# A change to a kernel

A Trainium2 kernel in raw Bass. Each change is traced through the code before it is run; then its result is given, and at the end why.

## The inputs

From the reference program:

~~~python
kernel_name = 'mk_xattn_seq_d2_seqx_r8_13e8ea'
~~~

The reference program's inputs, by name, type and shape:

~~~text
x: float32 [4, 256, 256]
ctx_2048: float32 [4, 512, 256]
mask_Bx1xSxS2_ff0: float32 [4, 1, 256, 512]
mask_BxS2_bf1: bool [4, 512]
L0_xattn_Wq: float32 [256, 256]
L0_xattn_bq: float32 [256]
L0_xattn_Wk: float32 [256, 64]
L0_xattn_bk: float32 [64]
L0_xattn_Wv: float32 [256, 64]
L0_xattn_bv: float32 [64]
L0_xattn_Wo: float32 [256, 256]
L0_xattn_bo: float32 [256]
L0_xattn_gamma: float32 [256]
L0_xattn_beta: float32 [256]
L1_xattn_ln1_w: float32 [256]
L1_xattn_ln1_b: float32 [256]
L1_xattn_q_w: float32 [256, 256]
L1_xattn_q_b: float32 [256]
L1_xattn_k_w: float32 [256, 256]
L1_xattn_k_b: float32 [256]
L1_xattn_v_w: float32 [256, 256]
L1_xattn_v_b: float32 [256]
L1_xattn_cproj_w: float32 [256, 256]
L1_xattn_cproj_b: float32 [256]
L1_xattn_ln2_w: float32 [256]
L1_xattn_ln2_b: float32 [256]
L1_xattn_fc_w: float32 [256, 1024]
L1_xattn_fc_b: float32 [1024]
L1_xattn_proj_w: float32 [1024, 256]
L1_xattn_proj_b: float32 [256]
~~~

## The kernel

This version passes the check below. Parts that the changes do not touch are left out, as marked.

~~~python
from contextlib import ExitStack
import numpy as np
import concourse.bass as bass
from concourse import mybir
ALU = mybir.AluOpType
ACT = mybir.ActivationFunctionType
AX = mybir.AxisListType
F32 = mybir.dt.float32
BF16 = mybir.dt.bfloat16
I32 = mybir.dt.int32
U8 = mybir.dt.uint8
B, LQ, LK, D = 4, 256, 512, 256
P = 128
QT, KT, C = LQ // P, LK // P, D // P
INNER = 4 * D
FT = INNER // P
HD = (8, 16)
NH = (32, 16)
NG = (8, 16)
KF = tuple(g * d for g, d in zip(NG, HD))
UH = 8
NU = tuple(h // UH for h in NH)
STEPS = 4
# ... lines 24 to 29 stand in the diff
PAIRS = len(Q_PART)
PROD = tuple(PAIRS * d for d in HD)
M_ROW = 96
MASK_ROW = M_ROW + 3
HALVES, HALF = 2, 64
UG = NG[0] // HALVES
GH = NH[0] // NG[0]
H_ROWS = PROD[0]
# ... lines 38 to 43 stand in the diff
UNITS = [(0, b, u) for b in range(B) for u in range(NU[0])] + [(1, b, u) for b in range(B) for u in range(NU[1])]
L1_FIRST = B * NU[0]
# ... lines 46 to 83 stand in the diff
    return [(n, b) for s, n, b in OPS if s == t and (names is None or n in names)]
COL = {}
# ... lines 86 to 89 left out
ROW = {n: i for i, n in enumerate(("bo", "gamma", "beta", "cb", "pb"))}
def build(nc, xT, x, ctxT, mask, keymask, keymaskT, Wq0, Wk0, Wv, Wo0, Wq1, Wk1, Wc1, fcw, pjw, cols, rows, eye, out):
    with ExitStack() as ctx:
        def sb(name, shape, dt=F32):
            return ctx.enter_context(nc.sbuf_tensor(name, shape, dt))
# ... lines 95 to 101 stand in the diff
        wk1 = sb("wk1", [P, C, D])
        wc1 = sb("wc1", [P, C, D])
        wmlp = sb("wmlp", [P, C * INNER + FT * D])
        wfc = wmlp[:, 0:C * INNER].rearrange("p (c n) -> p c n", c=C)
        wpj = wmlp[:, C * INNER:].rearrange("p (f n) -> p f n", f=FT)
        mk = wmlp[:, 0:B * QT * LK].rearrange("p (t k) -> p t k", k=LK)
        col = sb("col", [P, NCOL])
        row = sb("row", [P, len(ROW), D])
        ident = sb("ident", [P, P])
        identb = sb("identb", [P, P], BF16)
        colq = sb("colq", [P, 2, C])
        c0 = sb("c0", [P, 2, D])
# ... lines 114 to 134 stand in the diff
        mx = sb("mx", [P, 2, 2 * UH])
        mres = sb("mres", [P, 2, 2 * UH])
# ... lines 137 to 142 left out
        fT = sb("fT", [P, C, LQ])
# ... lines 144 to 146 left out
        res = sb("res", [P, B, QT, D])
        h1 = h0
        st6 = sb("st6", [P, QT, 6])
        mv = sb("mv", [P, 3, QT, 2])
        ve = sb("ve", [P, 3, QT])
        rstd = sb("rstd", [P, 3, QT])
        g = sb("g", [P, FT, LQ])
        bvb = g[:, 0:2, :].rearrange("p l (c m) -> p l c m", c=C)
        y = z
        sc = [ctx.enter_context(nc.psum_tensor(f"sc{i}", [P, LK], F32)) for i in range(SR)]
        stb = [ctx.enter_context(nc.psum_tensor(f"st{i}", [P, LK], F32)) for i in range(TR)]
        outp = ctx.enter_context(nc.psum_tensor("outp", [P, LK], F32))
        misc = [ctx.enter_context(nc.psum_tensor(f"misc{i}", [P, LK], F32)) for i in range(2)]
# ... lines 160 to 181 stand in the diff
            layer = UNITS[k // (2 * UH)][0]
            c = k % (2 * UH)
# ... lines 184 to 190 stand in the diff
        s_pinit = sem("pool_setup_step")
        s_kmr = sem("keymask_row_ready")
        s_dinit = sem("dve_setup_done")
# ... lines 194 to 200 stand in the diff
        s_mf = [sem(f"misc_full{i}") for i in range(2)]
        s_me = [sem(f"misc_read{i}") for i in range(2)]
        s_pt = sem("parts_ready")
# ... lines 204 to 210 stand in the diff
        s_st1 = [sem(f"stack1_in{i}") for i in range(CS)]
        s_sf = sem("scores_full")
        s_sr = sem("scores_reduced")
        s_tf = sem("shifted_full")
# ... lines 215 to 227 left out
        s_out = sem("out_written")
        def full(eng, n, b):
            bank, i = PLACE[n, b]
            eng.wait_ge(s_mf[bank], i + 1)
            return misc[bank]
        def take(eng, n, b):
            bank, i = PLACE[n, b]
            if i > 0:
                eng.wait_ge(s_me[bank], i)
            return misc[bank]
        def filled(ins, n, b):
            ins.then_inc(s_mf[PLACE[n, b][0]], 1)
        def freed(ins, n, b):
            return ins.then_inc(s_me[PLACE[n, b][0]], 1)
        def emptied(eng, b, *names):
            for n in names:
                bank, i = PLACE[n, b]
                eng.wait_ge(s_me[bank], i + 1)
        class Chain:
            def __init__(self, s):
                self.s, self.k = s, 0
            def link(self, eng, ins):
                ins.then_inc(self.s, 1)
                self.k += 1
                eng.wait_ge(self.s, self.k)
        def await_(eng, s, value):
# ... lines 254 to 268 stand in the diff
                eng.wait_ge(s_pt0, i + 1)
            else:
# ... lines 271 to 277 stand in the diff
            chain.link(eng, eng.tensor_copy(p3[:, 1], a))
            eng.tensor_tensor(p3[:, 2], a, p3[:, 1], ALU.subtract).then_inc(s_pt0 if i < FIRST else s_pt, 1)
# ... lines 280 to 282 left out
        def rowb(n):
            return row[:, ROW[n]:ROW[n] + 1, :].to_broadcast([P, QT, D])
        block = ctx.enter_context(nc.Block())
# ... lines 286 to 292 stand in the diff
                sp.dma_start(xs[:], x[b:b + 1].rearrange("o (t p) d -> p (o t) d", p=P)).then_inc(s_x, 16)
            def write(i):
                _, n, b = SPLITS[i]
                layer = int(n[1])
                d = HD[layer]
                if n[0] == "k":
                    dst, part_of, width = kd[layer], K_PART, LK
                    h0_, nh = (0, NG[0]) if layer == 0 else (int(n[-1]) * 8, 8)
                else:
                    dst, part_of, width = qd[layer], Q_PART, LQ
                    h0_, nh = 0, P // d
                parts_made(sp, i)
# ... lines 305 to 335 stand in the diff
                sp.dma_start(queries1(n)[0:R], qd[1][b:b + 1, 0:R, u * UH:(u + 1) * UH, :]
                             .rearrange("o r h t -> (o r) h t")).then_inc(s, 16)
            def max_rows(n):
                layer, b, u = UNITS[n]
                emptied(sp, n, "m")
                if layer == 1:
                    sp.wait_ge(s_sf, (n + 1) * STEPS * BANKS)
                    sp.dma_start(queries1(n)[M_ROW:M_ROW + 3], mrows[:, n % 2, :]).then_inc(s_mi[n % 2], 16)
                    return
# ... lines 345 to 351 stand in the diff
                sp.wait_ge(s_dinit, 1)
                sp.wait_ge(s_kmr, 1)
                sp.dma_start(kd[1][:, M_ROW:MASK_ROW].rearrange("b r h t -> (r h) b t"),
                             ones[0:n1].unsqueeze(1).to_broadcast([n1, B, LK])).then_inc(s_rows, 16)
                sp.dma_start(kd[1][:, MASK_ROW:MASK_ROW + 1].rearrange("b r h t -> b (r h) t"),
                             kmrow[:].unsqueeze(1).to_broadcast([B, NG[1], LK])).then_inc(s_rows, 16)
                sp.dma_start(qd[1][:, M_ROW:MASK_ROW].rearrange("b r h t -> (r h) b t"),
                             zeros[0:n1].unsqueeze(1).to_broadcast([n1, B, LQ])).then_inc(s_rows, 16)
                sp.dma_start(qd[1][:, MASK_ROW:MASK_ROW + 1].rearrange("b r h t -> (r h) b t"),
# ... lines 361 to 398 stand in the diff
                        read0(b, 0, UG, s_st0[b % 2])
                for n in range(L1_FIRST, len(UNITS)):
# ... lines 401 to 429 stand in the diff
            for l, n in enumerate(("bq0", "bq1")):
                k = COL[n][0]
                last = pool.tensor_scalar(colq[:, l, :], col[:, k:k + C], SCALE[l], None, ALU.mult)
            last.then_inc(s_const, 1)
            def masks():
                pool.wait_ge(s_km, 32)
                setup.link(pool, pool.tensor_scalar(kmcol[:], kmcol8[:], FAR, -FAR, ALU.mult, ALU.add))
                pool.tensor_scalar(kmrow[:], kmrow8[:], FAR, -FAR, ALU.mult,
                                   ALU.add).then_inc(s_kmr, 1)
# ... lines 439 to 444 left out
            def split_maxima(n):
                layer, s = UNITS[n][0], n % 2
                pool.wait_ge(s_sr, (n + 1) * STEPS * BANKS)
                if n > 1:
                    emptied(pool, n - 2, "m")
                hs = HALVES if layer == 0 else 1
                p3 = mparts[:, s, :].rearrange("p (s i c) -> p i s c", s=hs, i=3)
                m, a = (t[:, s, :].rearrange("p (s c) -> p s c", s=hs) for t in (mx, mres))
                chain.link(pool, pool.tensor_copy(p3[:, 0], m))
                chain.link(pool, pool.tensor_tensor(a, m, p3[:, 0], ALU.subtract))
                chain.link(pool, pool.tensor_copy(p3[:, 1], a))
                pool.tensor_tensor(p3[:, 2], a, p3[:, 1], ALU.subtract).then_inc(s_mp, 1)
            def inv_std(b, i):
                pool.wait_ge(s_mv, NORM[i, b] + 1)
                chain.link(pool, pool.tensor_scalar(ve[:, i, :], mv[:, i, :, 1], EPS[i], None, ALU.add))
                pool.tensor_tensor(rstd[:, i, :], ve[:, i, :], halfm[:], ALU.pow).then_inc(s_rs, 1)
            def add_bias(b):
# ... lines 462 to 479 stand in the diff
                        inv_std(b, 2)
                        emptied(pool, b, "w1")
                        pool.tensor_tensor(res[:, b], h1[:], row[:, ROW["pb"]:ROW["pb"] + 1, :].to_broadcast([P, QT, D]),
                                           ALU.add).then_inc(s_h1r, 1)
                for n, b in ops_at(k - LN_AT[0], ("w0",)):
                    pool.wait_ge(s_z0, b + 1)
                    chain.link(pool, pool.tensor_tensor(h0[:], z[:], rowb("gamma"), ALU.mult))
                    pool.tensor_tensor(x1[:], h0[:], rowb("beta"), ALU.add).then_inc(s_x1, 1)
                    pool.wait_ge(s_x1, b + 1)
                    pool.tensor_tensor(res[:, b], x1[:], c0[:, 1:2, :].to_broadcast([P, QT, D]),
# ... lines 490 to 497 stand in the diff
                    add_bias(b)
        @block.vector
        def _(dve):
            chain = Chain(s_dve)
# ... lines 502 to 508 stand in the diff
                m = full(dve, "flag", 0)
                freed(dve.tensor_reduce(flag[:], m[0:1, 0:P], AX.X, ALU.max), "flag", 0)
            def biases():
                m = full(dve, "c0", 0)
                for l, n in enumerate(("bo", "cb")):
                    ins = dve.tensor_tensor(c0[:, l, :], m[:, l * D:(l + 1) * D], row[:, ROW[n], :], ALU.add)
# ... lines 515 to 524 left out
            def normalise(n):
# ... lines 526 to 541 left out
                for h in range(2):
                    ins = dve.tensor_tensor(a[:, h], v[:, h, :, :, 0:d],
# ... lines 544 to 562 left out
            for t in range(-1, END):
                if 0 <= t < ALL * BANKS:
                    maxima(t)
                for n, b in ops_at(t):
# ... lines 567 to 579 left out
                    if n == "w1":
                        m = full(dve, n, b)
                        dve.wait_ge(s_x1r, B)
                        await_(dve, s_h1r, b)
                        freed(dve.tensor_tensor(flat(h1[:]), m[:], flat(res[:, b]), ALU.add), n, b)
                        emptied(dve, b, n)
# ... lines 586 to 595 stand in the diff
                            full(dve, "y1", b - 1)
# ... lines 597 to 603 stand in the diff
                    moments(b, 1, x1)
                for n, b in ops_at(t - LN_AT[2], ("w0",)):
                    centre(b, 1, x1).then_inc(s_z, 1)
        @block.scalar
# ... lines 608 to 616 stand in the diff
            act.dma_start(kmrow8[:], keymask).then_inc(s_km, 16)
            def exp(k):
                s, x = k // BANKS, k % BANKS
                layer, b, _ = UNITS[s // STEPS]
                kt, j = s % STEPS, BANK_ORDER[layer][x]
                act.wait_ge(s_tf, k + 1)
                if x == 0:
                    await_(act, s_pv, s - 2)
# ... lines 625 to 631 left out
            def take_values(b, t):
                m = full(act, f"v{t}", b)
                act.copy(vs[0][:, b, t, :, 0:HD[0]], m[:, 0:KF[0]].rearrange("p (g d) -> p g d", d=HD[0]))
                ins = act.copy(vs[1][:, b, t, :, 0:HD[1]],
                               m[:, KF[0]:KF[0] + KF[1]].rearrange("p (g d) -> p g d", d=HD[1]))
                freed(ins, f"v{t}", b)
# ... lines 638 to 648 stand in the diff
                        for c in range(C):
# ... lines 650 to 668 left out
            for t in range(-1, END):
# ... lines 670 to 675 left out
                for n, b in ops_at(t):
# ... lines 677 to 689 left out
                    if n[0] == "f" and n != "flag":
# ... lines 691 to 694 left out
                                                 bias=c1("fcb", 2 * i + k))
# ... lines 696 to 705 stand in the diff
                if s % STEPS == 0 and i == 0:
                    if layer == 1:
                        pe.wait_ge(s_st1[slot1(n)], 32 * ((n - L1_FIRST) // CS + 1))
# ... lines 709 to 714 left out
                await_(pe, s_sr, k - SR + 1)
# ... lines 716 to 722 stand in the diff
                ins = pe.matmul(sc[k % SR][:], left, right, start=True, stop=not more)
# ... lines 724 to 726 left out
            def shifted(s, x, add_mask):
# ... lines 728 to 733 left out
                bank = stb[k % TR]
                await_(pe, s_ex, k - TR + 1)
                more = add_mask and layer == 0
                if layer == 0:
# ... lines 738 to 744 stand in the diff
                    for i in range(2):
# ... lines 746 to 755 left out
            def values(s):
                n, kt = s // STEPS, s % STEPS
                layer, b, u = UNITS[n]
                w = HD[layer] + 1
                if n == 0 and kt == 0:
                    pe.wait_ge(s_dinit, 1)
                if kt == 0:
                    await_(pe, s_oe, n)
                    if u == 0 and layer == 0:
                        emptied(pe, b, *(f"v{t}" for t in range(KT)))
                pe.wait_ge(s_ex, (s + 1) * BANKS)
                for j in range(BANKS):
                    to = outp[VW * j:VW * j + w, :]
                    if layer == 0:
                        gs = j // 2 * UG + u
                        ins = pe.matmul(to, vs[0][:, b, kt, gs, :], pt[:, s % 3, j, :], start=kt == 0, stop=kt == KT - 1)
                    else:
                        for i in range(2):
                            ins = pe.matmul(to[:, i * LQ:(i + 1) * LQ], vs[1][:, b, kt, u * UH + 2 * j + i, :],
                                            pt[:, s % 3, j, i * LQ:(i + 1) * LQ],
                                            start=kt == 0 and i == 0, stop=kt == KT - 1, skip_group_check=True)
                ins.then_inc(s_pv, 1)
            def turn(m, src):
                for c in range(C):
# ... lines 780 to 821 stand in the diff
                    pe.wait_ge(s_mp, b + 1)
# ... lines 823 to 827 left out
                elif n in ("a0", "a1"):
                    layer = int(n[1])
                    first = b * NU[layer] + layer * L1_FIRST
# ... lines 831 to 878 stand in the diff
                attention(True)
# ... lines 880 to 916 left out
~~~

## The check

Each version is built for the chip and then run in the instruction-level simulator with its race detector on. The run must end, and the outputs must be finite and agree with the reference within bounds. A version can fail by a data race, a semaphore race, a deadlock, NaN or inf, wrong values, a read of memory that it has not written, or a refusal by the build. The simulator fills memory that was never written with NaN and refuses most reads of bytes that still belong to an earlier tile.

## Change 1, to the kernel above

~~~diff
--- before.py
+++ after.py
@@ -24,6 +24,7 @@
 BANKS = 4
 SR, TR = 3, 2
 LAG = 8
+PR = 3
 VW = 32
 Q_PART = (0, 0, 0, 1, 1, 2)
 K_PART = (0, 1, 2, 0, 1, 0)
@@ -38,6 +39,7 @@
 HM_ROWS = PROD[0] + 3
 BANK_ORDER = ((0, 2, 1, 3), (0, 1, 2, 3))
 CS = 4
+WIDE = UH * (LK + LQ)
 SCALE = tuple(float(d) ** -0.5 for d in HD)
 FAR = float(2.0 ** 127)
 EPS = (1e-6, 1e-5, 1e-5)
@@ -46,38 +48,116 @@
 BATCH_STEPS = NU[0] * STEPS
 ALL = len(UNITS) * STEPS
 LB = LAG * BANKS
-NEW = {"k0": 10, "q0": 19, "v0": 19, "v1": 20, "v2": 20, "v3": 26, "k1_0": 54, "k1_1": 66}
-SECOND = 4
-BIAS_AT = 37
-WHEN = {"m": 8, "o": LB + 9}
-TAIL = ({"a0": LB + 9, "w0": LB + 10, "y1": LB + 22, "q1": LB + 26},
-        {"a1": LB + 10, "w1": LB + 13, "y2": LB + 18,
-         "f0": LB + 20, "f1": LB + 20, "f2": LB + 22, "f3": LB + 22,
-         "p0": LB + 24, "p1": LB + 26, "p2": LB + 29, "p3": LB + 32})
-PV_AT = 3
-EV_AT = 3
+SLOTS = ALL * BANKS
+UNIT_SLOTS = STEPS * BANKS
+BATCH_SLOTS = BATCH_STEPS * BANKS
+L1_SLOT = L1_FIRST * UNIT_SLOTS
+PV_AT = 1
+EV_AT = 2
+EVACUATE = [(STEPS * n + STEPS - 1 + LAG + 1) * BANKS + EV_AT for n in range(len(UNITS))]
+LAST_PV = EVACUATE[-1]
 LN_AT = (2, 7, 10)
+MAX_AT = 3
 WRITE_AT = 6
-def timeline():
-    ops = [(-1, n, 0) for n in ("k0", "q0", "v0", "v1", "v2", "v3", "k1_0", "k1_1", "flag")]
-    ops.append((BIAS_AT, "c0", 0))
-    for b in range(1, B):
-        ops += [((b - 1) * BATCH_STEPS * BANKS + t + (SECOND if b == 1 and n[:2] != "k1" else 0), n, b) for n, t in NEW.items()]
-    last = [(STEPS * n + STEPS - 1) * BANKS for n in range(len(UNITS))]
-    for n, t in enumerate(last):
-        ops += [(t + at, name, n) for name, at in WHEN.items()]
+PARTS = {"k0": 4, "q0": 4, "v": 2, "k1": 4, "q1": 4, "c0": 4, "a": 1, "y": 1, "w": 4, "f": 4, "p": 8, "m": 1, "o": 1, "flag": 1}
+def parts_of(n):
+    return PARTS[n] if n in PARTS else PARTS[n[:2]] if n[:2] in PARTS else PARTS[n[0]]
+def schedule():
+    used, pieces, order = {}, {}, []
+    small = [(UNIT_SLOTS * (n + 1) + MAX_AT, "m", n) for n in range(len(UNITS))]
+    small += [(EVACUATE[n] + 5, "o", n) for n in range(len(UNITS))]
+    small.sort()
+    large = [(n, b) for b in range(B) for n in ("k0", "q0", "v0", "v1", "v2", "v3", "k1_0", "k1_1")]
     for b in range(B):
-        for layer in range(2):
-            t = last[layer * L1_FIRST + (b + 1) * NU[layer] - 1]
-            ops += [(t + at, name, b) for name, at in TAIL[layer].items()]
-    return sorted(ops, key=lambda o: o[0])
-OPS = timeline()
+        large += [(n, b) for n in ("a0", "w0", "y1", "q1", "a1", "w1", "y2", "f0", "f1", "f2", "f3", "p0", "p1")]
+    large.append(("c0", 0))
+    first = [(n, 0) for n in ("k0", "q0", "v0", "v1", "v2", "v3")] + [("flag", 0)]
+    for op in first:
+        order.append(op)
+        pieces.setdefault(-1, []).extend((*op, a) for a in range(parts_of(op[0])))
+        used[op] = -1
+    large = [op for op in large if op not in first]
+    def ready(n, b):
+        last = {0: (b + 1) * NU[0] - 1, 1: L1_FIRST + (b + 1) * NU[1] - 1}
+        after = {"k0": lambda: [(("k1_1", b - 2), 14)] if b > 1 else [],
+                 "q0": lambda: [(("q0", b - 1), 12)], "v": lambda: [(("k0", b), 0)], "k1": lambda: [(("k0", b), 0)],
+                 "a0": lambda: [(("o", last[0]), 2)], "w0": lambda: [(("a0", b), 1)],
+                 "y1": lambda: [(("w0", b), LN_AT[2] + 2)], "q1": lambda: [(("y1", b), 1)],
+                 "a1": lambda: [(("o", last[1]), 2)], "w1": lambda: [(("a1", b), 1)],
+                 "y2": lambda: [(("w1", b), LN_AT[0] + 3)], "f": lambda: [(("y2", b), 1)],
+                 "p": lambda: [(("f3", b), 1)], "c0": lambda: []}
+        key = n if n in after else n[:2] if n[:2] in after else n[0]
+        at = {"k0": BATCH_SLOTS * (b - 1) + 4, "q0": BATCH_SLOTS * (b - 1) + 8, "v": BATCH_SLOTS * (b - 1) + 16,
+              "k1": BATCH_SLOTS * b + 20, "c0": 40}.get(key, 0)
+        for op, d in after[key]():
+            if op not in used:
+                return None
+            at = max(at, used[op] + d)
+        return at
+    def due(n, b):
+        key = n if n in ("k0", "q0", "c0") else n[:2] if n[:2] == "k1" else n[0]
+        return {"k0": BATCH_SLOTS * b - 44, "q0": BATCH_SLOTS * b - 36, "v": BATCH_SLOTS * b + 16, "c0": 80,
+                "k1": BATCH_SLOTS * b + 56 if b < B - 1 else L1_SLOT + 56}.get(key, (ready(n, b) or 0) + 16)
+    bank_of, bank_free, last_bank, now = {}, [0, 0], (len(first) - 1) % 2, None
+    for i, op in enumerate(first):
+        bank_of[op] = i % 2
+    def start(op, busy):
+        nonlocal last_bank
+        bank = 1 - last_bank if busy is None else 1 - bank_of[busy]
+        bank_of[op], last_bank = bank, bank
+        order.append(op)
+    def finish(op, k):
+        used[op] = k + 1
+        bank_free[bank_of[op]] = k + 3
+    k = 0
+    while small or large or now:
+        row = pieces.setdefault(k, [])
+        while small and small[0][0] <= k:
+            _, n, b = small.pop(0)
+            start((n, b), now and now[0])
+            row.append((n, b, 0))
+            finish((n, b), k)
+        over = k > LAST_PV
+        credit = 1 if over else 0 if k % BANKS == PV_AT and k >= LB else 1 if k < L1_SLOT + LB else 2
+        while credit > 0:
+            if now is None:
+                can = [(due(*op), i, op) for i, op in enumerate(large) if ready(*op) is not None and ready(*op) <= k]
+                if not can or bank_free[1 - last_bank] > k and not over:
+                    break
+                op = min(can)[2]
+                large.remove(op)
+                start(op, None)
+                now = [op, 0]
+            op, a = now
+            row.append((*op, a))
+            now[1] += 1
+            credit -= 0 if over else 1
+            if now[1] == parts_of(op[0]):
+                finish(op, k)
+                now = None
+                if over:
+                    break
+        k += 1
+    for b in range(B):
+        for i in (0, 2):
+            used[f"f{i}", b] = used[f"f{i + 1}", b] if used[f"f{i}", b] <= LAST_PV else used[f"f{i}", b]
+    end = k + 2
+    seq, place = [0, 0], {}
+    for op in order:
+        place[op] = (bank_of[op], seq[bank_of[op]])
+        seq[bank_of[op]] += 1
+    rank = {op: i for i, op in enumerate(order)}
+    ops = sorted(((k, *op) for op, k in used.items()), key=lambda o: (o[0], rank[o[1], o[2]]))
+    return ops, place, pieces, end
+OPS, PLACE, PIECES, END = schedule()
 AT = {(n, b): t for t, n, b in OPS}
-PLACE = {(n, b): (i % 2, i // 2) for i, (_, n, b) in enumerate(OPS)}
-END = max(AT.values()) + 1
-EVACUATE = [(STEPS * n + STEPS - 1 + LAG + 1) * BANKS + EV_AT for n in range(len(UNITS))]
 SPLITS = [(AT[n, b], n, b) for _, n, b in OPS if n in ("k0", "q0", "k1_0", "k1_1", "q1")]
 SPLIT = {(n, b): i for i, (_, n, b) in enumerate(SPLITS)}
+def split_at(i):
+    at = SPLITS[i][0]
+    return at if at < 0 else UNIT_SLOTS * -(-at // UNIT_SLOTS)
+def write_at(i):
+    return max(split_at(i) + WRITE_AT + 4 * (i > 0 and split_at(i) == split_at(i - 1)), SPLITS[i][0])
 def halves(i):
     return C if SPLITS[i][1][0] == "q" else 1
 def ops_at(t, names=None):
@@ -95,7 +175,7 @@
         def sem(name):
             return ctx.enter_context(nc.semaphore(name))
         wq0 = sb("wq0", [P, C, D])
-        wk0 = sb("wk0", [P, C, KF[0]])
+        wk0 = sb("wk0", [P, (C + 1) * KF[0]])
         wv = sb("wv", [P, C, KF[0] + KF[1]])
         wo0 = sb("wo0", [P, C, D])
         wq1 = sb("wq1", [P, C, D])
@@ -114,21 +194,19 @@
         halfm = sb("halfm", [P, QT])
         ones = sb("ones", [P, LK], BF16)
         zeros = sb("zeros", [P, LQ], BF16)
-        stacks = sb("stacks", [P, 2, UH * LK + UH * LQ], BF16)
         mabs = sb("mabs", [P, 1])
         flag = sb("flag", [1, 1])
         kmrow8 = sb("kmrow8", [B, LK], U8)
         kmrow = sb("kmrow", [B, LK], BF16)
         kmcol8 = sb("kmcol8", [P, B * KT], U8)
         kmcol = sb("kmcol", [P, B * KT])
-        cxT = sb("cxT", [P, C, LK])
+        cxT = sb("cxT", [P, 2, C, LK])
         xTs = sb("xTs", [P, C, LQ])
         xs = sb("xs", [P, QT, D])
         xr = xs
-        pf = sb("pf", [P, 2, LK])
-        parts = sb("parts", [P, 2, 3, LK], BF16)
-        ks0 = sb("ks0", [P, 2, UG, LK], BF16)
-        qs0 = sb("qs0", [P, 2, UG * GH, LQ], BF16)
+        pf = sb("pf", [P, PR, LK])
+        parts = sb("parts", [P, PR, 3, LK], BF16)
+        stack0 = sb("stack0", [P, 2, WIDE], BF16)
         ks1 = sb("ks1", [P, 2, UH, LK], BF16)
         qs1 = sb("qs1", [P, 2, UH, LQ], BF16)
         vs = (sb("vs0", [P, B, KT, NG[0], HD[0] + 1]), sb("vs1", [P, B, KT, NG[1], HD[1] + 1]))
@@ -160,22 +238,22 @@
         D_ROWS = (H_ROWS, MASK_ROW + 1)
         kd = tuple(nc.dram_tensor(f"kd{l}", [B, D_ROWS[l], NG[l], LK], BF16).ap() for l in range(2))
         qd = tuple(nc.dram_tensor(f"qd{l}", [B, D_ROWS[l], NH[l], LQ], BF16).ap() for l in range(2))
-        WIDE = UH * LK + UH * LQ
-        spare = stacks[:].rearrange("p s w -> p (s w)")
+        def keys0(b):
+            return stack0[:, b % 2, 0:UG * LK].rearrange("p (u k) -> p u k", u=UG)
+        def queries0(b):
+            return stack0[:, b % 2, UG * LK:WIDE].rearrange("p (h q) -> p h q", q=LQ)
         def slot1(n):
             return (n - L1_FIRST) % CS
         def queries1(n):
             s = slot1(n)
             if s < 2:
                 return qs1[:, s]
-            o = (s - 2) * WIDE + UH * LK
-            return spare[:, o:o + UH * LQ].rearrange("p (h t) -> p h t", h=UH)
+            return stack0[:, s - 2, UH * LK:WIDE].rearrange("p (h t) -> p h t", h=UH)
         def keys1(n):
             s = slot1(n)
             if s < 2:
                 return ks1[:, s]
-            o = (s - 2) * WIDE
-            return spare[:, o:o + UH * LK].rearrange("p (h t) -> p h t", h=UH)
+            return stack0[:, s - 2, 0:UH * LK].rearrange("p (h t) -> p h t", h=UH)
         def half_rows(half, rows):
             return slice(half * HALF, half * HALF + rows)
         def score_place(k):
@@ -184,7 +262,7 @@
             half = 1 - c % HALVES if layer == 0 else 0
             h, t = divmod(c // HALVES, QT) if layer == 0 else divmod(c, QT)
             return half, h, t
-        W_COUNT = (4, 1, 1, 3, 1, 2)
+        W_COUNT = (3, 1, 1, 3, 1, 2, 1)
         s_w = [sem(f"weights_in{i}") for i in range(len(W_COUNT))]
         s_mask = sem("mask_in")
         s_km = sem("keymask_in")
@@ -194,7 +272,7 @@
         s_const = sem("consts_ready")
         s_fl = sem("mask_magnitude_ready")
         s_mkc = sem("mask_clamped")
-        s_ctx = sem("ctx_in")
+        s_ctx = [sem(f"ctx_in{i}") for i in range(2)]
         s_xT = sem("xT_in")
         s_x = sem("x_in")
         s_xr = sem("xr_ready")
@@ -204,7 +282,7 @@
         s_pt0 = sem("first_parts_ready")
         s_pool = sem("pool_step")
         s_dve = sem("dve_step")
-        s_wr = [sem(f"parts_written{i}") for i in range(2)]
+        s_wr = [sem(f"parts_written{i}") for i in range(PR)]
         s_rows = sem("constant_rows_written")
         s_st0 = [sem(f"stack0_in{i}") for i in range(2)]
         s_stu = sem("stack0_first_unit_in")
@@ -254,15 +332,17 @@
             if value > 0:
                 eng.wait_ge(s, value)
         def write_count(i):
-            return sum(16 * PAIRS for k in range(i % 2, i + 1, 2))
+            return sum(16 * PAIRS for k in range(i % PR, i + 1, PR))
         def stack0_count(b):
             return 16 * 2 * HALVES * (b // 2 + 1)
         def max_count(n):
             return sum(16 * HALVES if UNITS[k][0] == 0 else 16 for k in range(n % 2, n + 1, 2))
-        norms = sorted([(AT["w0", b], 0, b) for b in range(B)] + [(AT["w0", b] + LN_AT[1], 1, b) for b in range(B)]
-                       + [(AT["w1", b], 2, b) for b in range(B)])
-        NORM = {(i, b): k for k, (_, i, b) in enumerate(norms)}
-        ZS = {nb: k for k, nb in enumerate([(n, b) for _, n, b in OPS if n in ("y1", "y2")])}
+        norms = sorted([(AT["w0", b], 0, 0, b) for b in range(B)] + [(AT["w0", b] + LN_AT[1], 1, 1, b) for b in range(B)]
+                       + [(AT["w1", b], 0, 2, b) for b in range(B)])
+        NORM = {(i, b): k for k, (_, _, i, b) in enumerate(norms)}
+        centred = sorted([(AT["w1", b] + LN_AT[0], 0, "y2", b) for b in range(B)]
+                         + [(AT["w0", b] + LN_AT[2], 1, "y1", b) for b in range(B)])
+        ZS = {(n, b): k for k, (_, _, n, b) in enumerate(centred)}
         FIRST = 2
         def parts_made(eng, i):
             if i < FIRST:
@@ -271,7 +351,7 @@
                 eng.wait_ge(s_pt, i - FIRST + 1)
         def split(eng, chain, i):
             _, name, b = SPLITS[i]
-            s, r = i % 2, KF[0] if name == "k0" else P
+            s, r = i % PR, KF[0] if name == "k0" else P
             emptied(eng, b, name)
             a, p3 = pf[0:r, s, :], parts[0:r, s]
             chain.link(eng, eng.tensor_tensor(a, a, p3[:, 0], ALU.subtract))
@@ -286,7 +366,7 @@
         @block.sync
         def _(sp):
             def load_ctx(b):
-                sp.dma_start(cxT[:], ctxT[b:b + 1].rearrange("o (c p) k -> p (o c) k", p=P)).then_inc(s_ctx, 16)
+                sp.dma_start(cxT[:, b % 2], ctxT[b:b + 1].rearrange("o (c p) k -> p (o c) k", p=P)).then_inc(s_ctx[b % 2], 16)
             def load_xT(b):
                 sp.dma_start(xTs[:], xT[b:b + 1].rearrange("o (c p) q -> p (o c) q", p=P)).then_inc(s_xT, 16)
             def load_x(b):
@@ -305,31 +385,34 @@
                 for k in range(PAIRS):
                     n = nh * halves(i)
                     to = dst[b:b + 1, k * d:(k + 1) * d, h0_:h0_ + n, :].rearrange("o d (c h) t -> (o h) d c t", h=nh)
-                    sp.dma_start(to, parts[0:nh * d, i % 2, part_of[k], :].rearrange("p (c t) -> p c t", t=width)
-                                 ).then_inc(s_wr[i % 2], 16)
+                    sp.dma_start(to, parts[0:nh * d, i % PR, part_of[k], :].rearrange("p (c t) -> p c t", t=width)
+                                 ).then_inc(s_wr[i % PR], 16)
             def written(*names):
                 for key in names:
                     i = SPLIT[key]
-                    sp.wait_ge(s_wr[i % 2], write_count(i))
+                    sp.wait_ge(s_wr[i % PR], write_count(i))
             def read0(b, u0, u1, s):
                 written(("k0", b), ("q0", b))
                 if b > 1:
                     sp.wait_ge(s_tf, (b - 1) * NU[0] * STEPS * BANKS)
                 elif b == 0:
                     sp.wait_ge(s_dinit, 1)
-                    sp.wait_ge(s_pinit, 2)
+                    sp.wait_ge(s_pinit, 3)
                 for half in range(HALVES):
                     r, g = half_rows(half, H_ROWS), half * UG
-                    sp.dma_start(ks0[r, b % 2, u0:u1, :], kd[0][b, :, g + u0:g + u1, :]).then_inc(s, 16)
-                    sp.dma_start(qs0[r, b % 2, u0 * GH:u1 * GH, :],
+                    sp.dma_start(keys0(b)[r, u0:u1, :], kd[0][b, :, g + u0:g + u1, :]).then_inc(s, 16)
+                    sp.dma_start(queries0(b)[r, u0 * GH:u1 * GH, :],
                                  qd[0][b, :, (g + u0) * GH:(g + u1) * GH, :]).then_inc(s, 16)
             def read1(n):
                 _, b, u = UNITS[n]
                 if n == L1_FIRST:
                     sp.wait_ge(s_rows, 64)
                 written((f"k1_{u}", b), ("q1", b))
-                if n - L1_FIRST >= CS:
+                c = n - L1_FIRST
+                if c >= CS:
                     sp.wait_ge(s_tf, (n - CS + 1) * STEPS * BANKS)
+                elif c >= 2:
+                    sp.wait_ge(s_tf, (B - 2 + c - 1) * BATCH_SLOTS)
                 s, R = s_st1[slot1(n)], MASK_ROW + 1
                 sp.dma_start(keys1(n)[0:R], kd[1][b:b + 1, 0:R, u * UH:(u + 1) * UH, :]
                              .rearrange("o r h t -> (o r) h t")).then_inc(s, 16)
@@ -345,7 +428,7 @@
                 w = 3 * 2 * UH // HALVES
                 for half in range(HALVES):
                     r = half * HALF + H_ROWS
-                    sp.dma_start(qs0[r:r + 3, b % 2, u * GH:(u + 1) * GH, :],
+                    sp.dma_start(queries0(b)[r:r + 3, u * GH:(u + 1) * GH, :],
                                  mrows[half * w:(half + 1) * w, n % 2, :]).then_inc(s_mi[n % 2], 16)
             def constant_rows():
                 n1 = 3 * NG[1]
@@ -361,38 +444,38 @@
                              ones[0:NH[1], 0:LQ].unsqueeze(1).to_broadcast([NH[1], B, LQ])).then_inc(s_rows, 16)
             def read1_at(n):
                 _, b, u = UNITS[n]
-                used = max(0, n - CS + 1) * STEPS if n - L1_FIRST >= CS else 0
-                return max((used + LAG) * BANKS, AT["q1", b] + 4 * BANKS + 2 * BANKS * u)
+                c = n - L1_FIRST
+                used = n - CS + 1 if c >= CS else (B - 2 + c - 1) * NU[0] if c >= 2 else 0
+                made = max(write_at(SPLIT[key, b]) for key in ("q1", f"k1_{u}"))
+                return max(used * UNIT_SLOTS + LB if used else 0, made + 8 + 2 * u)
             def read0_at(b):
-                free = ((b - 1) * NU[0] * STEPS + LAG) * BANKS if b > 1 else 0
-                return max(free, AT["q0", b] + 2 * BANKS)
+                free = (b - 1) * BATCH_SLOTS + LB if b > 1 else 0
+                return max(free, write_at(SPLIT["q0", b]) + 8)
             def load(i, tile, src):
                 sp.dma_start(tile[:], src).then_inc(s_w[i], 16)
             load_ctx(0)
             load_xT(0)
+            sp.wait_ge(s_w[6], 16 * W_COUNT[6])
             sp.wait_ge(s_w[0], 16 * W_COUNT[0])
             sp.dma_start(mk, mask.rearrange("b (t p) k -> p (b t) k", p=P)).then_inc(s_mask, 16)
             load(2, wk1, Wk1.rearrange("(c p) n -> p c n", p=P))
+            load_ctx(1)
             for i in range(FIRST):
                 write(i)
             read0(0, 0, 1, s_stu)
             read0(0, 1, UG, s_st0[0])
-            full(sp, "k1_1", 0)
-            load_ctx(1)
+            full(sp, "q0", 0)
             load_xT(1)
             load(3, wo0, Wo0.rearrange("(c p) n -> p c n", p=P))
             load(3, wc1, Wc1.rearrange("(c p) n -> p c n", p=P))
             load(3, row, rows.to_broadcast([P, len(ROW), D]))
             load_x(0)
             load(4, wq1, Wq1.rearrange("(c p) n -> p c n", p=P))
-            for i, (at, _, _) in enumerate(SPLITS):
-                if at == -1 and i >= FIRST:
-                    write(i)
             for k in range(END + 1):
                 for n, b in ops_at(k, ("m",)):
                     max_rows(b)
-                for i, (at, _, _) in enumerate(SPLITS):
-                    if at >= 0 and at + WRITE_AT == k:
+                for i in range(FIRST, len(SPLITS)):
+                    if write_at(i) == k:
                         write(i)
                 for b in range(1, B):
                     if read0_at(b) == k:
@@ -401,29 +484,33 @@
                     if read1_at(n) == k:
                         read1(n)
                 for n, b in ops_at(k - 1) if k > 0 else ():
-                    if n == "k1_1" and b < B - 1:
+                    if n == "q0" and b < B - 1:
                         full(sp, n, b)
-                        load_ctx(b + 1)
                         load_xT(b + 1)
+                    if n == "k1_1" and b < B - 2:
+                        full(sp, n, b)
+                        load_ctx(b + 2)
                     if n == "w0" and b < B - 1:
                         emptied(sp, b, n)
                         load_x(b + 1)
-                    if n == f"p{QT * C - 1}":
+                    if n[0] == "p":
                         emptied(sp, b, n)
-                        sp.dma_start(out[b:b + 1].rearrange("o (t p) d -> p (o t) d", p=P), y[:]).then_inc(s_out, 16)
+                        t = int(n[1])
+                        sp.dma_start(out[b:b + 1, t * P:(t + 1) * P].rearrange("o p d -> (o p) d"), y[:, t, :]).then_inc(s_out, 16)
                 if k == (BATCH_STEPS - 2) * BANKS:
                     constant_rows()
-                if k == (L1_FIRST * STEPS + LAG) * BANKS:
-                    sp.wait_ge(s_tf, L1_FIRST * STEPS * BANKS)
+                if k == L1_SLOT + LB:
+                    sp.wait_ge(s_tf, L1_SLOT)
                     sp.dma_start(wfc, fcw.rearrange("(c p) n -> p c n", p=P)).then_inc(s_w[5], 16)
                     sp.dma_start(wpj, pjw.rearrange("(c p) n -> p c n", p=P)).then_inc(s_w[5], 16)
-            sp.wait_ge(s_out, 16 * B)
+            sp.wait_ge(s_out, 16 * QT * B)
         @block.gpsimd
         def _(pool):
             chain = Chain(s_pool)
             setup = Chain(s_pinit)
+            setup.link(pool, pool.memset(wk0[:, C * KF[0]:], 0.0))
             setup.link(pool, pool.memset(halfm[:], -0.5))
-            setup.link(pool, pool.memset(ks0[HALF + 32:P], 1.0))
+            setup.link(pool, pool.memset(stack0[HALF + 32:P, :, 0:UG * LK], 1.0))
             for l in range(2):
                 setup.link(pool, pool.memset(vs[l][:].rearrange("p b t h d -> p (b t h) d")[:, :, HD[l]:HD[l] + 1], 1.0))
             pool.wait_ge(s_w[0], 16 * W_COUNT[0])
@@ -462,18 +549,21 @@
                 emptied(pool, 0, "c0")
                 pool.wait_ge(s_x, 16 * (b + 1))
                 pool.tensor_tensor(xr[:], xs[:], c0[:, 0:1, :].to_broadcast([P, QT, D]), ALU.add).then_inc(s_xr, 1)
-            for i, (at, _, _) in enumerate(SPLITS):
-                if at == -1 and i >= FIRST:
-                    split(pool, chain, i)
+            def clamp(b):
+                t = slice(b * QT, (b + 1) * QT)
+                pool.tensor_scalar(mk[:, t], mk[:, t], -FAR, FAR, ALU.max, ALU.min).then_inc(s_mkc, 1)
             biases()
             pool.tensor_copy(identb[:], ident[:]).then_inc(s_eye, 1)
             masks()
             pool.wait_ge(s_fl, 1)
-            pool.tensor_scalar(mk, mk, -FAR, FAR, ALU.max, ALU.min).then_inc(s_mkc, 1)
+            clamp(0)
             for k in range(END):
+                if k % UNIT_SLOTS == 0 and 0 < k <= SLOTS:
+                    split_maxima(k // UNIT_SLOTS - 1)
+                for b in range(1, B):
+                    if k == (b - 1) * BATCH_SLOTS + 2 * UNIT_SLOTS:
+                        clamp(b)
                 for n, b in ops_at(k):
-                    if n == "m":
-                        split_maxima(b)
                     if n == "w0":
                         inv_std(b, 0)
                     if n == "w1":
@@ -490,8 +580,8 @@
                                        ALU.add).then_inc(s_x1r, 1)
                 for n, b in ops_at(k - LN_AT[1], ("w0",)):
                     inv_std(b, 1)
-                for i, (at, _, _) in enumerate(SPLITS):
-                    if at == k:
+                for i in range(FIRST, len(SPLITS)):
+                    if split_at(i) == k:
                         split(pool, chain, i)
                 b, at = k // (BATCH_STEPS * BANKS), k % (BATCH_STEPS * BANKS)
                 if b < B and at == (BATCH_STEPS - 2) * BANKS:
@@ -502,7 +592,7 @@
             dve.memset(ones[:], 1.0)
             dve.memset(zeros[:], 0.0)
             dve.memset(outp[:], 0.0)
-            dve.memset(ks0[32:HALF], 1.0).then_inc(s_dinit, 1)
+            dve.memset(stack0[32:HALF, :, 0:UG * LK], 1.0).then_inc(s_dinit, 1)
             def find_mask():
                 dve.wait_ge(s_mask, 16)
                 dve.tensor_reduce(mabs[:], mk, AX.XY, ALU.max, apply_absolute_value=True).then_inc(s_fl, 1)
@@ -586,10 +676,9 @@
                         moments(b, 2, h1)
                     if n[0] == "p":
                         m = full(dve, n, b)
-                        q, c = divmod(int(n[1]), C)
-                        c = slice(c * P, (c + 1) * P)
+                        q = int(n[1])
                         dve.wait_ge(s_h1r, b + 1)
-                        freed(dve.tensor_tensor(y[:, q, c], m[:, 0:P], res[:, b, q, c], ALU.add), n, b)
+                        freed(dve.tensor_tensor(y[:, q, :], m[:, 0:D], res[:, b, q, :], ALU.add), n, b)
                 for n, b in ops_at(t - LN_AT[0], ("w0", "w1")):
                     if n == "w0":
                         if b > 0:
@@ -597,7 +686,7 @@
                         centre(b, 0, h0).then_inc(s_z0, 1)
                     if n == "w1":
                         full(dve, "y2" if b else "y1", b - 1 if b else B - 1)
-                        await_(dve, s_out, 16 * b)
+                        await_(dve, s_out, 16 * QT * b)
                         centre(b, 2, h1).then_inc(s_z, 1)
                 for n, b in ops_at(t - LN_AT[1], ("w0",)):
                     dve.wait_ge(s_x1, b + 1)
@@ -608,9 +697,10 @@
         def _(act):
             def load(i, tile, src):
                 act.dma_start(tile[:], src).then_inc(s_w[i], 16)
+            act.dma_start(wk0[:, 0:C * KF[0]].rearrange("p (c n) -> p c n", c=C),
+                          Wk0.rearrange("(c p) n -> p c n", p=P)).then_inc(s_w[6], 16)
+            load(0, wq0, Wq0.rearrange("(c p) n -> p c n", p=P))
             load(0, col, cols)
-            load(0, wk0, Wk0.rearrange("(c p) n -> p c n", p=P))
-            load(0, wq0, Wq0.rearrange("(c p) n -> p c n", p=P))
             load(0, ident, eye)
             load(1, wv, Wv.rearrange("(c p) n -> p c n", p=P))
             act.dma_start(kmcol8[:], keymaskT).then_inc(s_km, 16)
@@ -638,11 +728,11 @@
             def project(name, b):
                 m = full(act, name, b)
                 i = SPLIT[name, b]
-                s = i % 2
+                s = i % PR
                 r = KF[0] if name == "k0" else P
-                if i > 1:
-                    parts_made(act, i - 2)
-                    act.wait_ge(s_wr[s], write_count(i - 2))
+                if i >= PR:
+                    parts_made(act, i - PR)
+                    act.wait_ge(s_wr[s], write_count(i - PR))
                 for to in (parts[0:r, s, 0, :], pf[0:r, s, :]):
                     if name[0] == "q":
                         l = int(name[1])
@@ -696,10 +786,6 @@
                         freed(ins, n, b)
         @block.tensor
         def _(pe):
-            def product(out_, pairs):
-                for i, (l, r) in enumerate(pairs):
-                    ins = pe.matmul(out_, l, r, start=i == 0, stop=i == len(pairs) - 1)
-                return ins
             def scores(s, i, add_mask):
                 n = s // STEPS
                 layer, b, u = UNITS[n]
@@ -716,7 +802,7 @@
                 more = add_mask and layer == 0
                 if layer == 0:
                     r = half_rows(half, H_ROWS)
-                    left, right = qs0[r, b % 2, u * GH + h, t * P:(t + 1) * P], ks0[r, b % 2, u, :]
+                    left, right = queries0(b)[r, u * GH + h, t * P:(t + 1) * P], keys0(b)[r, u, :]
                 else:
                     r = slice(0, MASK_ROW + 1)
                     left, right = queries1(n)[r, h, t * P:(t + 1) * P], keys1(n)[r, h, :]
@@ -738,7 +824,7 @@
                     half, pair = divmod(j, 2)
                     r = half_rows(half, HM_ROWS)
                     h = u * GH + 2 * pair
-                    ins = pe.matmul(bank[:], ks0[r, b % 2, u, kt * P:(kt + 1) * P], qs0[r, b % 2, h:h + 2, :],
+                    ins = pe.matmul(bank[:], keys0(b)[r, u, kt * P:(kt + 1) * P], queries0(b)[r, h:h + 2, :],
                                     start=True, stop=not more)
                 else:
                     r = slice(0, M_ROW + 3)
@@ -780,42 +866,54 @@
                     for t in range(QT):
                         ins = pe.transpose(m[:, c * LQ + t * P:c * LQ + (t + 1) * P], src[:, t, c * P:(c + 1) * P], ident[:])
                 return ins
-            def to_model(m, w):
-                for t in range(QT):
-                    ins = product(m[:, t * D:(t + 1) * D], [(fT[:, c, t * P:(t + 1) * P], w[:, c, :]) for c in range(C)])
-                return ins
-            def queries(m, w, src):
-                for o in range(C):
-                    ins = product(m[:, o * LQ:(o + 1) * LQ], [(w[:, c, o * P:(o + 1) * P], src[:, c, :]) for c in range(C)])
-                return ins
-            def dense(n, b):
-                m = take(pe, n, b)
+            def to_model(m, w, a):
+                t, c = divmod(a, C)
+                return pe.matmul(m[:, t * D:(t + 1) * D], fT[:, c, t * P:(t + 1) * P], w[:, c, :],
+                                 start=c == 0, stop=c == C - 1)
+            def queries(m, w, src, a):
+                o, c = divmod(a, C)
+                return pe.matmul(m[:, o * LQ:(o + 1) * LQ], w[:, c, o * P:(o + 1) * P], src[:, c, :],
+                                 start=c == 0, stop=c == C - 1)
+            def keys(m, w, b, a):
+                h, c = divmod(a, C)
+                h = slice(h * LQ, (h + 1) * LQ)
+                return pe.matmul(m[:, h], w(c), cxT[:, b % 2, c, h], start=c == 0, stop=c == C - 1)
+            def dense(n, b, a):
+                m = take(pe, n, b) if a == 0 else misc[PLACE[n, b][0]]
                 if n == "k0":
-                    if b == 0:
-                        pe.wait_ge(s_w[0], 16 * W_COUNT[0])
-                    pe.wait_ge(s_ctx, 16 * (b + 1))
-                    ins = product(m[0:KF[0], :], [(wk0[:, c, :], cxT[:, c, :]) for c in range(C)])
+                    if a == 0:
+                        if b == 0:
+                            pe.wait_ge(s_pinit, 1)
+                            pe.wait_ge(s_w[6], 16 * W_COUNT[6])
+                        pe.wait_ge(s_ctx[b % 2], 16 * (b // 2 + 1))
+                    ins = keys(m, lambda c: wk0[:, c * KF[0]:c * KF[0] + P], b, a)
                 elif n == "q0":
-                    pe.wait_ge(s_xT, 16 * (b + 1))
-                    ins = queries(m, wq0, xTs)
+                    if a == 0:
+                        if b == 0:
+                            pe.wait_ge(s_w[0], 16 * W_COUNT[0])
+                        pe.wait_ge(s_xT, 16 * (b + 1))
+                    ins = queries(m, wq0, xTs, a)
                 elif n[0] == "v":
-                    if b == 0:
+                    if b == 0 and a == 0:
                         pe.wait_ge(s_w[1], 16 * W_COUNT[1])
                     t = int(n[1])
-                    ins = product(m[:, 0:KF[0] + KF[1]], [(cxT[:, c, t * P:(t + 1) * P], wv[:, c, :]) for c in range(C)])
+                    ins = pe.matmul(m[:, 0:KF[0] + KF[1]], cxT[:, b % 2, a, t * P:(t + 1) * P], wv[:, a, :],
+                                    start=a == 0, stop=a == C - 1)
                 elif n[:2] == "k1":
-                    if b == 0:
+                    if b == 0 and a == 0:
                         pe.wait_ge(s_w[2], 16 * W_COUNT[2])
                     o = int(n[-1])
-                    ins = product(m[:], [(wk1[:, c, o * P:(o + 1) * P], cxT[:, c, :]) for c in range(C)])
+                    ins = keys(m, lambda c: wk1[:, c, o * P:(o + 1) * P], b, a)
                 elif n == "flag":
                     pe.wait_ge(s_fl, 1)
                     ins = pe.transpose(m[0:1, 0:P], mabs[:], ident[:])
                 elif n == "c0":
-                    pe.wait_ge(s_const, 2)
-                    pe.wait_ge(s_w[3], 16 * W_COUNT[3])
-                    for l, w in enumerate((wo0, wc1)):
-                        ins = product(m[:, l * D:(l + 1) * D], [(bvb[:, l, c, :], w[:, c, :]) for c in range(C)])
+                    if a == 0:
+                        pe.wait_ge(s_const, 2)
+                        pe.wait_ge(s_w[3], 16 * W_COUNT[3])
+                    l, c = divmod(a, C)
+                    ins = pe.matmul(m[:, l * D:(l + 1) * D], bvb[:, l, c, :], (wo0, wc1)[l][:, c, :],
+                                    start=c == 0, stop=c == C - 1)
                 elif n == "m":
                     if b == 0:
                         pe.wait_ge(s_eye, 1)
@@ -831,48 +929,50 @@
                     for k in range(NU[layer]):
                         emptied(pe, first + k, "o")
                     ins = turn(m, att)
-                elif n == "w0":
-                    emptied(pe, b, "a0")
-                    ins = to_model(m, wo0)
-                elif n == "w1":
-                    emptied(pe, b, "a1")
-                    ins = to_model(m, wc1)
+                elif n in ("w0", "w1"):
+                    if a == 0:
+                        emptied(pe, b, "a" + n[1])
+                    ins = to_model(m, wo0 if n == "w0" else wc1, a)
                 elif n in ("y1", "y2"):
                     pe.wait_ge(s_z, ZS[n, b] + 1)
                     ins = turn(m, z)
                 elif n == "q1":
-                    if b == 0:
-                        pe.wait_ge(s_w[4], 16 * W_COUNT[4])
-                    emptied(pe, b, "y1")
-                    ins = queries(m, wq1, fT)
+                    if a == 0:
+                        if b == 0:
+                            pe.wait_ge(s_w[4], 16 * W_COUNT[4])
+                        emptied(pe, b, "y1")
+                    ins = queries(m, wq1, fT, a)
                 elif n[0] == "f":
-                    if b == 0:
-                        pe.wait_ge(s_w[5], 16 * W_COUNT[5])
-                    emptied(pe, b, "y2")
-                    i = int(n[1])
-                    for k in range(2):
-                        o = 2 * i + k
-                        ins = product(m[:, k * LQ:(k + 1) * LQ], [(wfc[:, c, o * P:(o + 1) * P], fT[:, c, :]) for c in range(C)])
+                    if a == 0:
+                        if b == 0:
+                            pe.wait_ge(s_w[5], 16 * W_COUNT[5])
+                        emptied(pe, b, "y2")
+                    k, c = divmod(a, C)
+                    o = 2 * int(n[1]) + k
+                    ins = pe.matmul(m[:, k * LQ:(k + 1) * LQ], wfc[:, c, o * P:(o + 1) * P], fT[:, c, :],
+                                    start=c == 0, stop=c == C - 1)
                 else:
-                    t, c = divmod(int(n[1]), C)
-                    emptied(pe, b, *(f"f{i}" for i in range(FT // 2)))
-                    ins = product(m[:, 0:P], [(g[:, f, t * P:(t + 1) * P], wpj[:, f, c * P:(c + 1) * P]) for f in range(FT)])
-                filled(ins, n, b)
+                    t = int(n[1])
+                    if a == 0:
+                        emptied(pe, b, *(f"f{i}" for i in range(FT // 2)))
+                    ins = pe.matmul(m[:, 0:D], g[:, a, t * P:(t + 1) * P], wpj[:, a, :], start=a == 0, stop=a == FT - 1)
+                if a == parts_of(n) - 1:
+                    filled(ins, n, b)
             def attention(add_mask):
                 for k in range(END):
                     t, i = k // BANKS, k % BANKS
-                    if add_mask and k == 0:
-                        pe.wait_ge(s_mkc, 1)
+                    if add_mask and k < L1_SLOT and k % BATCH_SLOTS == 0:
+                        pe.wait_ge(s_mkc, k // BATCH_SLOTS + 1)
                     if t < ALL:
                         scores(t, i, add_mask)
                     if 0 <= t - LAG < ALL:
                         shifted(t - LAG, i, add_mask)
                     if i == PV_AT and 0 <= t - LAG - 1 < ALL:
                         values(t - LAG - 1)
-                    for n, b in ops_at(k):
-                        dense(n, b)
-            for n, b in ops_at(-1):
-                dense(n, b)
+                    for n, b, a in PIECES.get(k, ()):
+                        dense(n, b, a)
+            for n, b, a in PIECES[-1]:
+                dense(n, b, a)
             emptied(pe, 0, "flag")
             masked = pe.value_load(flag[0:1, 0:1].bitcast(I32))
             with pe.If(masked != 0):
~~~

### Trace

1. Hunks in order.
- Constants: `PR = 3`, `WIDE`, `PV_AT` 3→1, `EV_AT` 3→2.
- `timeline()` becomes `schedule()`. Dense work is cut into `PIECES`; `PLACE`, `OPS`, `END`, `split_at` and `write_at` come from it.
- `wk0` is widened by 64 columns. `stacks`, `ks0` and `qs0` are replaced by `stack0`. `cxT` is doubled; `pf` and `parts` get three slots.
- Semaphores: `s_w[6]`, two `s_ctx`, three `s_wr`. `norms` and `centred` are re-sorted.
- SP: loads, `read0`, `read1`, `max_rows` and per-half output stores.
- Pool: `wk0` pad memset, `stack0` memsets, per-batch `clamp`, `split_maxima` at unit boundaries.
- DVE: `p` is 256 columns wide. ACT: load order, `PR` in `project`. PE: one matmul per piece, transposes apart.

2. Space. Per partition, `stacks` (24576 B), `ks0` (8192) and `qs0` (16384) leave, and `stack0` takes 24576. Growth is `cxT` 4096, `pf` 2048, `parts` 3072 and `wk0` 256, so the total shrinks.

3. `wk0` pad: is any column unread or unwritten? For c=1 the stationary operand is columns 64..191. The DMA fills 0..127 and the memset fills 128..191. PE waits `s_pinit` 1 (the first link) and `s_w[6]`. `project` reads rows 0..63 only. Closed. `s_w[0]` now counts col, wq0 and ident, which is 3.

4. Accumulation in one bank. `keys` runs h0c0 (start), h0c1, h1c0 (start), h1c1. The second start clears bits over the whole bank, but h0 is already complete, and the Trainium skill's PSUM page says the flag clears bits and keeps data. Interleaved small ops go to the bank opposite the busy one. `p` takes 8 matmuls into 256 columns, within one bank.

5. `stack0` shared with layer 1. Slot 2 (n=18) reuses half 0, last used by batch 2. `read1` waits `s_tf` ≥ (4-2+2-1)*64 = 192, which is the end of batch 2. Slot 3 waits 256, the end of batch 3. Both are ordered. The ones rows 32:64 and 96:128 precede `read0(0)` through `s_dinit` 1 and `s_pinit` 3.

6. Three-slot `parts`. Early trips of `schedule()`: k0_1 takes k=4..7 (used 8), q0_1 11..14 (15), k1_0 22..25 (26), k1_1 26..29 (30). Splits fall at 16, 16, 32, 32 and writes at 22, 26, 38, 42. Split 5 at 30 needs split 2, written at 22. Later reuses are further apart. q1_3 follows o15 (295): a0 at 298, w0 done at 302, y1 at about 315, q1 done by about 320. That is below 336, so its read at or before 350 precedes unit 22 at slot 352.

7. Misc bank turnover. `finish` sets `used = k + 1` and `bank_free = k + 3`, so up to `LAST_PV` a large op restarts a bank only after its reader's slot. A small op has no such test, but its predecessor's reader sits at a t no later than its own slot in the ordinary case. That holds only while `used` is not changed afterwards.

8. `used` is changed afterwards: `used[f"f{i}", b] = used[f"f{i + 1}", b]` for i = 0 and 2 while at or below LAST_PV = 418. Banks and pieces were already fixed with f0's earlier time. Can f1 land on f0's bank? Run batch 0:
- o17 is at EVACUATE[17]+5 = 322+5 = 327; call its bank x. `used` is 328, so a1 is ready at 330.
- k=330: a1 on 1-x, used 331. w1 is ready at 332.
- k=332, 334 (333 is a PV slot with credit 0): w1 on x, used 335, and `bank_free[x]` is 337. y2 is ready at 335+5 = 340.
- k=339: m20 on 1-x, `bank_free` 342.
- k=340: y2 on x, used 341. f is ready at 342.
- k=342: f0 starts on 1-x with 2 pieces.
- k=343: o18 (338+5) arrives while f0 is busy and goes to bank x, so `last_bank = x`. f0's last two pieces finish; `used` is 344 and `bank_free[1-x]` is 346.
- k=344: the next bank is `1 - last_bank` = 1-x, which is f0's own bank; 346 > 344, so break. k=345 has credit 0.
- k=346: f1 starts on 1-x. Pieces run at 346 and 347; `used` is 348.
- The final loop moves f0 from 344 to 348.

9. What does that do at run time? At slot 346 PE runs `dense("f1", 0, 0)`, whose `take` waits `s_me[1-x]` to cover f0, the entry just before it on that bank. ACT frees f0 only in `ops_at(348)`. PE is in order, so `shifted` for slots 347 and 348 is not issued.

10. Can ACT reach t=348? `exp(k)` waits `s_tf` ≥ k+1. `shifted` index 315 is issued at PE slot 347 and 316 at slot 348. The lines that place `exp` in ACT's loop (670-675) are left out. If it is run at t - LB, matching PE's `t - LAG`, ACT stops at t=347 on `s_tf` ≥ 316 while PE waits for ACT at 348. A lag of one slot also stops, at 348. Only a lag of two or more slots would escape. `TR = 2` permits such a lag, so the printed lines do not exclude it.

11. Does another line free f0 earlier? `freed` for an f op sits under ACT's `if n[0] == "f"` inside `ops_at(t)`, and DVE's printed branches do not handle f. `bank_free` was meant to guard the reuse but holds 346, computed from the old time. No printed line closes this.

12. Remaining places. `clamp(b)` runs at 32, 96 and 160, before batches at 64, 128 and 192, and PE waits `s_mkc` b+1. Output waits count 16*QT per batch. `s_ctx[b % 2]` counts b//2+1. `load_ctx(b+2)` follows `full("k1_1", b)`, after the later of that half's readers except `v`; v2_1 and v3_1 finish at 31 and 34, before k1_1 of batch 1. Batch 0's v pieces were issued earlier on PE.

13. Weighing. Storage, counts and the stack handover close. The deferred f0 release puts f1 behind f0 in one bank while ACT is told to read f0 only after f1. The cycle is fixed by the static schedule and depends on no timing, given the ordinary position of `exp`. The forecast is a deadlock at about slot 346; the one reservation is the unseen ACT loop lines.

Verdict before the run: it deadlocks (chance of passing: 27 in 100).

### Result

The version deadlocked.

~~~text
DeadlockException: Deadlock detected!
simulate(): machine quiescent with 11 timeline(s) still parked — deadlock:
  Core 0: PE waits for ACT, ACT waits for PE.
  The program has branches, so an instruction said to be still to come may never run.
  Core 0: PE is stuck at I-9419 (EventSemaphore, just before kernel.py:952): misc_read0 (Sem122) is 46 and must be >= 47. ACT I-2974 (Activation, kernel.py:784) would add 1, but comes 5 instructions after I-2968, where ACT is stuck; 20 more instructions would add to it.
  Core 0: ACT is stuck at I-2968 (Activation, kernel.py:716): shifted_full (Sem141) is 315 and must be >= 316. PE I-9426 (Matmult, kernel.py:833) would add 1, but comes 5 instructions after I-9419, where PE is stuck; 68 more instructions would add to it.
  Core 0: SP is stuck at I-365 (DMACopy, kernel.py:417): shifted_full (Sem141) is 315 and must be >= 320. PE I-9426 (Matmult, kernel.py:833) would add 1, but comes 5 instructions after I-9419, where PE is stuck; 68 more instructions would add to it.
  C
~~~

## Trying a fix

Steps 8 to 10 found this. PE's `misc_read0` wait for 47 is f1's `take` at slot 346, after f0 on bank 0. `shifted_full` 315 is slot 346's count; ACT needs 316 from slot 347, before f0's release at 348. The deferral must respect the next user of f0's bank.

~~~diff
--- before.py
+++ after.py
@@ -141,5 +141,9 @@
     for b in range(B):
         for i in (0, 2):
-            used[f"f{i}", b] = used[f"f{i + 1}", b] if used[f"f{i}", b] <= LAST_PV else used[f"f{i}", b]
+            op, late = (f"f{i}", b), used[f"f{i + 1}", b]
+            begun = {(n, c): s for s, line in pieces.items() for n, c, a in line if a == 0}
+            following = [begun[o] for o in order[order.index(op) + 1:] if bank_of[o] == bank_of[op]]
+            if used[op] <= LAST_PV and (not following or following[0] >= late):
+                used[op] = late
     end = k + 2
     seq, place = [0, 0], {}
~~~

The next entry on f0's bank is f1 at 346, below 348, so f0 stays at 344 and is freed before f1 needs the bank. f2 may still move from 351 to 353, since p0 takes its bank at 354. Small operations and all batches get the same test. No count, bank or storage changes. The remaining risk is a later fault in the tail or a left-out ACT line that expects paired f reads. Chance of passing: 77 in 100.

The patched version passed the check.

The run confirms that moving f0's release only when the next entry on its bank starts no earlier removes the deadlock; the patched version was not run on a chip. The patch cures the fault and adds no wait. In batch 0 it gives up the pairing of f0 with f1, and keeps f2's with f3. The forecast's risk about paired f reads was a guess at left-out ACT lines.

## Why change 1 failed

Two in-order queues must not each wait for a later instruction of the other; that comes from the code and the message. Before the change, `timeline()` gave f0 and f1 one time and `PLACE` alternated banks over the same list, so time and bank agreed. The Trainium skill's page on debugging hangs lists unsatisfiable semaphore waits as a cause, so a chip would hang too (not run).

The trace in hindsight. Step 8 decided it, and steps 9 and 10 gave the stuck slot; all three hold on recount.

A sentence of step 6 is false, though the verdict does not rest on it. It says that later reuses of `parts` are further apart, but `k1_0` of batch 2 (split 13) is projected at slot 155 and needs `q1` of batch 0 (split 10), written at 150. That is five slots against eight, and still in order.

Step 10 rested on left-out ACT loop lines. The result settles its doubt: ACT stopped at `exp(315)`, so `exp` runs without the two-slot lag that would have escaped. The trace named no second fault, and the patched version showed none in the check.

To carry over. When a static schedule assigns banks and then moves a reader's time, recompute every reuse of that bank with the moved time. Check that the producer's in-order queue can still reach what the reader's queue needs first.
